# Expert stage: the shared rows of batch 3 are gathered in the `held` tile and added by one accumulating DMA, with the chain's tables and counts redone

A Trainium2 kernel in raw Bass, reviewed for correctness before it was run.

## The reference

~~~python
import numpy as np
import jax
import jax.numpy as jnp
def _softmax(x, axis=-1):
    return jax.nn.softmax(x, axis=axis)
def _gelu(x):
    return jax.nn.gelu(x, approximate=True)
def _silu(x):
    return jax.nn.silu(x)
def _sigmoid(x):
    return jax.nn.sigmoid(x)
def _layernorm(x, axis=-1, eps=1e-05):
    m = jnp.mean(x, axis=axis, keepdims=True)
    v = jnp.var(x, axis=axis, keepdims=True)
    return (x - m) / jnp.sqrt(v + eps)
def _scatter_add(tgt, idx, src, axis=0):
    return tgt.at[idx].add(src)
def _segment_sum(src, seg, n):
    return jax.ops.segment_sum(src, seg, n)
kernel_name = 'mk_xattn_ffn_d1_seqx_r4_fd9c96'
def setup_inputs(seed: int=0):
    np.random.seed(seed)
    _w = jnp.asarray
    def _rec_inputs():
        import jax
        import jax.numpy as jnp
        _rk = jax.random.key(seed)
        x = -0.0005207 + 1.001 * jax.random.normal(jax.random.fold_in(_rk, 1), (4, 512, 512), jnp.float32)
        _lenS = 512 - jax.random.randint(jax.random.fold_in(_rk, 7), (4,), 0, max(1, 512 // 4) + 1, jnp.int32)
        _lenS2 = 512 - jax.random.randint(jax.random.fold_in(_rk, 8), (4,), 0, max(1, 512 // 4) + 1, jnp.int32)
        _ctx_2048P = jax.random.normal(jax.random.fold_in(_rk, 12), (4, 16, 512), jnp.float32)
        _ctx_2048c = jax.random.dirichlet(jax.random.fold_in(_rk, 512), 0.3 * jnp.ones((16,), jnp.float32), (4, 512))
        _ctx_2048t = jnp.einsum('bsk,bkd->bsd', _ctx_2048c, _ctx_2048P)
        _ctx_2048t = _ctx_2048t * jax.lax.rsqrt(jnp.mean(jnp.square(_ctx_2048t)) + 1e-12) * 0.953939
        ctx_2048 = -5.72187e-05 + 0.999849 * (_ctx_2048t + 0.3 * jax.random.normal(jax.random.fold_in(_rk, 612), (4, 512, 512), jnp.float32))
        _validS = jnp.arange(512)[None, :] < _lenS[:, None]
        _validS2 = jnp.arange(512)[None, :] < _lenS2[:, None]
        _causal = jnp.tril(jnp.ones((512, 512), dtype=bool))
        mask_BxSx4224_bf0 = jnp.logical_not(jnp.ones((4, 512, 1056), dtype=bool))
        return (x, ctx_2048, mask_BxSx4224_bf0)
    x, ctx_2048, mask_BxSx4224_bf0 = _rec_inputs()
    def _L0_xattn_setup():
        import jax, jax.numpy as jnp
        import numpy as np
        import math
        DIM = 512
        B, Q_LEN, KV_LEN = (8, 128, 1024)
        key = jax.random.key(seed)
        ks = jax.random.split(key, 8)
        x = jax.random.normal(ks[0], (B, Q_LEN, DIM), dtype=jnp.float32)
        mask = jnp.zeros((B, Q_LEN, KV_LEN + Q_LEN), dtype=bool)
        k_cache = jax.random.normal(ks[1], (B, KV_LEN, DIM), dtype=jnp.float32)
        v_cache = jax.random.normal(ks[2], (B, KV_LEN, DIM), dtype=jnp.float32)
        scale = 1.0 / math.sqrt(DIM)
        wq = jax.random.normal(ks[3], (DIM, DIM), dtype=jnp.float32) * scale
        wk = jax.random.normal(ks[4], (DIM, DIM), dtype=jnp.float32) * scale
        wv = jax.random.normal(ks[5], (DIM, DIM), dtype=jnp.float32) * scale
        wo = jax.random.normal(ks[6], (DIM, DIM), dtype=jnp.float32) * scale
        return {'x': x, 'mask': mask, 'k_cache': k_cache, 'v_cache': v_cache, 'wq': wq, 'wk': wk, 'wv': wv, 'wo': wo}
    _L0_xattn_all = _L0_xattn_setup()
    _L0_xattn_in = {k: v for k, v in _L0_xattn_all.items() if k in ('wq', 'wk', 'wv', 'wo')}
    del _L0_xattn_all
    def _L0_ffn_setup():
        import jax, jax.numpy as jnp
        import numpy as np
        E = 64
        K = 6
        CAP = 128
        SCALE = 1.0
        H = 512
        I = 192
        SI = I * 2
        B, S = (2, 256)
        def _moe(x, gate_w, gate_up_proj, down_proj, shared_gate_w, shared_up_w, shared_down_w):
            b, s, h = x.shape
            T = b * s
            xf = x.reshape(T, h)
            scores = jax.nn.softmax(xf @ gate_w.T, axis=-1)
            topk_w, topk_idx = jax.lax.top_k(scores, K)
            topk_w = topk_w * SCALE
            flat_e = topk_idx.reshape(-1)
            order = jnp.argsort(flat_e)
            sorted_e = flat_e[order]
            sorted_tok = (order // K).astype(jnp.int32)
            sorted_w = topk_w.reshape(-1)[order]
            counts = jnp.zeros((E,), jnp.int32).at[flat_e].add(1)
            offsets = jnp.cumsum(counts) - counts
            pos = jnp.arange(T * K, dtype=jnp.int32) - offsets[sorted_e]
            buf_tok = jnp.full((E, CAP), T, jnp.int32).at[sorted_e, pos].set(sorted_tok, mode='drop')
            buf_w = jnp.zeros((E, CAP), x.dtype).at[sorted_e, pos].set(sorted_w, mode='drop')
            xp = jnp.concatenate([xf, jnp.zeros((1, h), x.dtype)], axis=0)
            gx = xp[buf_tok]
            gu = jnp.einsum('ech,ehi->eci', gx, gate_up_proj)
            g, u = jnp.split(gu, 2, axis=-1)
            hid = jax.nn.silu(g) * u
            eo = jnp.einsum('eci,eih->ech', hid, down_proj) * buf_w[..., None]
            routed = jnp.zeros((T + 1, h), x.dtype).at[buf_tok.reshape(-1)].add(eo.reshape(-1, h))[:T]
            shared = jax.nn.silu(xf @ shared_gate_w.T) * (xf @ shared_up_w.T) @ shared_down_w.T
            return (routed + shared).reshape(b, s, h)
        key = jax.random.key(seed)
        ks = jax.random.split(key, 7)
        x = jax.random.normal(ks[0], (B, S, H), jnp.float32)
        gate_w = jax.random.normal(ks[1], (E, H), jnp.float32) * 0.02
        gate_up_proj = jax.random.normal(ks[2], (E, H, 2 * I), jnp.float32) * 0.02
        down_proj = jax.random.normal(ks[3], (E, I, H), jnp.float32) * 0.02
        shared_gate_w = jax.random.normal(ks[4], (SI, H), jnp.float32) * 0.02
        shared_up_w = jax.random.normal(ks[5], (SI, H), jnp.float32) * 0.02
        shared_down_w = jax.random.normal(ks[6], (H, SI), jnp.float32) * 0.02
        return dict(x=x, gate_w=gate_w, gate_up_proj=gate_up_proj, down_proj=down_proj, shared_gate_w=shared_gate_w, shared_up_w=shared_up_w, shared_down_w=shared_down_w)
    _L0_ffn_all = _L0_ffn_setup()
    _L0_ffn_in = {k: v for k, v in _L0_ffn_all.items() if k in ('gate_w', 'gate_up_proj', 'down_proj', 'shared_gate_w', 'shared_up_w', 'shared_down_w')}
    del _L0_ffn_all
    return {'x': x, 'ctx_2048': ctx_2048, 'mask_BxSx4224_bf0': mask_BxSx4224_bf0, 'L0_xattn_wq': _L0_xattn_in['wq'], 'L0_xattn_wk': _L0_xattn_in['wk'], 'L0_xattn_wv': _L0_xattn_in['wv'], 'L0_xattn_wo': _L0_xattn_in['wo'], 'L0_ffn_gate_w': _L0_ffn_in['gate_w'], 'L0_ffn_gate_up_proj': _L0_ffn_in['gate_up_proj'], 'L0_ffn_down_proj': _L0_ffn_in['down_proj'], 'L0_ffn_shared_gate_w': _L0_ffn_in['shared_gate_w'], 'L0_ffn_shared_up_w': _L0_ffn_in['shared_up_w'], 'L0_ffn_shared_down_w': _L0_ffn_in['shared_down_w']}
def reference(x, ctx_2048, mask_BxSx4224_bf0, L0_xattn_wq, L0_xattn_wk, L0_xattn_wv, L0_xattn_wo, L0_ffn_gate_w, L0_ffn_gate_up_proj, L0_ffn_down_proj, L0_ffn_shared_gate_w, L0_ffn_shared_up_w, L0_ffn_shared_down_w):
    import jax
    import jax.numpy as jnp
    def _L0_xattn_ref(x, mask, k_cache, v_cache, wq, wk, wv, wo):
        import jax, jax.numpy as jnp
        import numpy as np
        import math
        DIM = 512
        B, Q_LEN, KV_LEN = (8, 128, 1024)
        q = jnp.einsum('bsd,ed->bse', x, wq)
        k_new = jnp.einsum('bsd,ed->bse', x, wk)
        v_new = jnp.einsum('bsd,ed->bse', x, wv)
        k = jnp.concatenate([k_cache, k_new], axis=1)
        v = jnp.concatenate([v_cache, v_new], axis=1)
        scale = 1.0 / math.sqrt(q.shape[-1])
        scores = jnp.einsum('bqd,bkd->bqk', q, k) * scale
        attn = jax.nn.softmax(scores, axis=-1)
        out = jnp.einsum('bqk,bkd->bqd', attn, v)
        return jnp.einsum('bqd,ed->bqe', out, wo)
    def _L0_ffn_ref(x, gate_w, gate_up_proj, down_proj, shared_gate_w, shared_up_w, shared_down_w):
        import jax, jax.numpy as jnp
        import numpy as np
        E = 64
        K = 6
        CAP = 128
        SCALE = 1.0
        H = 512
        I = 192
        SI = I * 2
        B, S = (2, 256)
        def _moe(x, gate_w, gate_up_proj, down_proj, shared_gate_w, shared_up_w, shared_down_w):
            b, s, h = x.shape
            T = b * s
            xf = x.reshape(T, h)
            scores = jax.nn.softmax(xf @ gate_w.T, axis=-1)
            topk_w, topk_idx = jax.lax.top_k(scores, K)
            topk_w = topk_w * SCALE
            flat_e = topk_idx.reshape(-1)
            order = jnp.argsort(flat_e)
            sorted_e = flat_e[order]
            sorted_tok = (order // K).astype(jnp.int32)
            sorted_w = topk_w.reshape(-1)[order]
            counts = jnp.zeros((E,), jnp.int32).at[flat_e].add(1)
            offsets = jnp.cumsum(counts) - counts
            pos = jnp.arange(T * K, dtype=jnp.int32) - offsets[sorted_e]
            buf_tok = jnp.full((E, CAP), T, jnp.int32).at[sorted_e, pos].set(sorted_tok, mode='drop')
            buf_w = jnp.zeros((E, CAP), x.dtype).at[sorted_e, pos].set(sorted_w, mode='drop')
            xp = jnp.concatenate([xf, jnp.zeros((1, h), x.dtype)], axis=0)
            gx = xp[buf_tok]
            gu = jnp.einsum('ech,ehi->eci', gx, gate_up_proj)
            g, u = jnp.split(gu, 2, axis=-1)
            hid = jax.nn.silu(g) * u
            eo = jnp.einsum('eci,eih->ech', hid, down_proj) * buf_w[..., None]
            routed = jnp.zeros((T + 1, h), x.dtype).at[buf_tok.reshape(-1)].add(eo.reshape(-1, h))[:T]
            shared = jax.nn.silu(xf @ shared_gate_w.T) * (xf @ shared_up_w.T) @ shared_down_w.T
            return (routed + shared).reshape(b, s, h)
        return _moe(x, gate_w, gate_up_proj, down_proj, shared_gate_w, shared_up_w, shared_down_w)
    x = x + _L0_xattn_ref(_layernorm(x, axis=-1), mask_BxSx4224_bf0, ctx_2048, ctx_2048, L0_xattn_wq, L0_xattn_wk, L0_xattn_wv, L0_xattn_wo)
    x = x + _L0_ffn_ref(_layernorm(x, axis=-1), L0_ffn_gate_w, L0_ffn_gate_up_proj, L0_ffn_down_proj, L0_ffn_shared_gate_w, L0_ffn_shared_up_w, L0_ffn_shared_down_w)
    return x
_drawn_inputs = setup_inputs
def setup_inputs(seed=0):
    import zlib
    import numpy as np
    out = dict(_drawn_inputs(seed))
    spreads = {}
    factors = {'L0_ffn_gate_w': 8.0,
     'L0_ffn_gate_up_proj': 8.0,
     'L0_ffn_down_proj': 8.0,
     'L0_ffn_shared_gate_w': 8.0,
     'L0_ffn_shared_up_w': 8.0,
     'L0_ffn_shared_down_w': 8.0}
    for name, (base, spread) in spreads.items():
        noise = np.random.default_rng([zlib.crc32(name.encode()), seed]).standard_normal(out[name].shape)
        drawn = base * np.exp(spread * noise) if base else spread * noise
        out[name] = jnp.asarray(drawn.astype(out[name].dtype))
    for name, factor in factors.items():
        out[name] = (out[name] * factor).astype(out[name].dtype)
    return out
~~~

## The kernel before

This version passed the check below.

Parts that the change does not touch are left out, as marked.

~~~python
from contextlib import ExitStack
import numpy as np
import concourse.bass as bass
from concourse import mybir
F32 = mybir.dt.float32
F32R = mybir.dt.float32r
BF16 = mybir.dt.bfloat16
I32 = mybir.dt.int32
U32 = mybir.dt.uint32
ALU = mybir.AluOpType
ACT = mybir.ActivationFunctionType
AX = mybir.AxisListType
P = 128
B, S, D = 4, 512, 512
T = B * S
C = D // P
NT = S // P
KV = 2 * S
E, K, CAP = 64, 6, 128
I = 192
SI = 2 * I
EPS = 1e-5
SCALE = float(D) ** -0.5
ROWS = T + CAP
OVER = float(1 << 20)
SQ = 32
QUADS = P // SQ
BANKS = 4
FIRST = [("xnT", i) for i in range(NT)] + [("q", m) for m in range(C)] + [("k", m) for m in range(C)] + [("v", 0)]
# ... lines 30 to 37 left out
GROUPS = {"first": FIRST, True: groups_of(True), False: groups_of(False)}
PER = len(GROUPS[True])
assert PER % BANKS == 0
AT = {key: {name: n for n, name in enumerate(groups)} for key, groups in GROUPS.items()}
SPLIT = {key: [g for g in groups if g[0] in ("xnT", "q", "k", "v", "pT", "av", "x2T")]
         for key, groups in GROUPS.items()}
SPLIT_AT = {key: {name: n for n, name in enumerate(groups)} for key, groups in SPLIT.items()}
FIRST_ITEMS = ["wq'", "wk'", "gate", "ctxT'", "wv'"]
ITEMS = ["ctx", "wo", "ctxT'", "wq'", "wk'", "wv'"]
LAST_ITEMS = ["ctx", "wo", "sg", "su", "sd"]
POINTS = 4 + 3 + 2 * C
AT_ONCE = 4
WSLOT = {"wq'": 0, "wk'": 1, "wv'": 0, "wo": 1}
# ... lines 51 to 62 left out
def attention_and_router(nc, ctx, sem, t, table, x2_rows, second_sum, x2T_kept, kept):
    def sb(name, shape, dt=F32):
        return ctx.enter_context(nc.sbuf_tensor(name, shape, dt))
# ... lines 66 to 142 left out
    bank = ctx.enter_context(nc.psum_tensor("bank", [P, BANKS, 512], F32))
    scores = ctx.enter_context(nc.psum_tensor("scores", [P, 2, KV], F32))
# ... lines 145 to 287 left out
    def clear_sum(sp, b):
        zeros = x2_rows[T:ROWS, :]
        if b == 1:
            sp.wait_ge(pads_stored, 48)
            sp.dma_start(second_sum[T:ROWS, :], zeros).then_inc(kept.sum_cleared, 16)
        half = T // P // 2
        first = LEAD_TILES if b == 1 else half
# ... lines 295 to 297 left out
    def sync(sp, before_last_rows):
        def load_item(b, key, name, source_batch=None):
            n = item_place(b, key, name)
            sp.wait_ge(item_low, n + 1)
# ... lines 302 to 354 left out
        for c in range(C):
            loaded = stage_loaded[0] if c == C - 1 else wq_loaded[c]
            sp.dma_start(to[:, c * D:(c + 1) * D], weight_source["wq'"][:, c * D:(c + 1) * D]).then_inc(loaded, 16)
        for name in FIRST_ITEMS[1:]:
            load_item(0, "first", name, 0)
        sp.wait_ge(const_ready, 1)
        pad_rows = pbuf[:, 0, 0:2 * E]
        zero_rows = pbuf[:, 1, 0:D]
        sp.dma_start(table.rearrange("(s e) b -> s (e b)", s=CAP), pad_rows).then_inc(pads_stored, 16)
        sp.dma_start(x2_rows[T:ROWS, :], zero_rows).then_inc(pads_stored, 16)
        sp.dma_start(t["out"][T:ROWS, :], zero_rows).then_inc(pads_stored, 16)
# ... lines 366 to 565 left out
    def vector(dve, two):
# ... lines 567 to 585 left out
        def first_layernorm():
# ... lines 587 to 593 left out
            def first_variance(i):
                dve.wait_ge(vec_step, stats_made[i])
                link(dve.bn_aggr(mv[:, i, :], stats[:, i, :]))
                dve.tensor_scalar(veps[:, i:i + 1], mv[:, i, 1:2], EPS, None, ALU.add).then_inc(tile_var, 1)
            def first_apply(i):
                dve.wait_ge(tile_rstd, i + 1)
# ... lines 600 to 615 left out
        def variances():
            for i in range(NT):
                last = dve.bn_aggr(mv[:, i, :], stats[:, i, :])
            link(last)
            dve.tensor_scalar(veps[:, :], mv[:, :, 1], EPS, None, ALU.add).then_inc(var_ready, 1)
        def layernorm_apply():
            for i in range(NT):
# ... lines 623 to 635 left out
        def last_routes(b, after):
# ... lines 637 to 648 left out
            link(last)
            dve.tensor_scalar(negtop[:, :], top8[:, :, 0], -1.0, None, ALU.mult).then_inc(negtop_ready, 1)
            for i in range(NT):
                last = dve.max_index(arg8[:, i, :], top8[:, i, :], logits[:, i, :])
# ... lines 653 to 664 left out
            link(dve.tensor_tensor(chosen[:, :, :], third[0], third[1], ALU.add))
            dve.tensor_tensor(chosen_b[:, :, :], chosen[:, :, :], third[2], ALU.add).then_inc(chosen_ready, 1)
            two.dve_hid(dve, 0)
            after(("pos", 0))
# ... lines 669 to 717 left out
        def body(b, more):
# ... lines 719 to 779 left out
            for i in range(NT):
# ... lines 781 to 787 left out
                link(dve.bn_aggr(mv2[:, i, :], stats2[:, i, :]))
                dve.tensor_scalar(veps2[:, i:i + 1], mv2[:, i, 1:2], EPS, None,
                                  ALU.add).then_inc(var_ready, 1)
                if i:
                    second_norm(i - 1)
            if not more:
                second_norm(NT - 1)
                l(*[("x2T", i) for i in range(NT)])
# ... lines 796 to 824 left out
            link(last)
            dve.tensor_scalar(negtop[:, :], top8[:, :, 0], -1.0, None, ALU.mult).then_inc(negtop_ready, 1)
            for i in range(NT):
                last = dve.max_index(arg8[:, i, :], top8[:, i, :], logits[:, i, :])
# ... lines 829 to 834 left out
            hot_of = hot.rearrange("p (i k) e -> p i k e", k=K)
            link(dve.tensor_tensor(hot_of[:, :, 0:3, :], hot_of[:, :, 0:3, :], hot_of[:, :, 3:6, :], ALU.add))
            link(dve.tensor_tensor(hot_of[:, :, 0, :], hot_of[:, :, 0, :], hot_of[:, :, 1, :], ALU.add))
            link(dve.tensor_tensor(chosen[:, :, :], hot_of[:, :, 0, :], hot_of[:, :, 2, :], ALU.add))
            dve.tensor_copy(chosen_b[:, :, :], chosen[:, :, :])
            for i in range(NT):
                link(dve.tensor_tensor(earlier[:, i + 1, :], earlier[:, i, :], chosen[:, i, :], ALU.add))
            dve.nop().then_inc(chosen_ready, 1)
            if more:
# ... lines 844 to 848 left out
            for n in range(2):
# ... lines 850 to 860 left out
                link(dve.scalar_tensor_tensor(out=slotf[:, two, :], in0=posk[:, two, :], scalar=float(E),
                                              in1=argf[:, two, :], op0=ALU.mult, op1=ALU.add))
                dve.tensor_copy(rows[:, two, :, 0], tok[:, two].unsqueeze(2).to_broadcast([P, 2, K]))
                dve.tensor_tensor(rows[:, two, :, 1], e8[:, two, 0:K],
                                  einv[:, two].unsqueeze(2).to_broadcast([P, 2, K]), ALU.mult)
                link(dve.tensor_tensor(slot[:, two, :], slotf[:, two, :], over[:, two, :], ALU.add))
                dve.nop().then_inc(rows_ready, 1)
                if n == 0:
                    maximum(b + 1, 1)
                    block_pair(b + 1)
            dve.tensor_copy(earlier[:, 0, :], earlier[:, NT, :])
            link(dve.tensor_scalar(tok[:, :], tok[:, :], float(S), None, ALU.add))
        dve.nop().then_inc(group_taken, BANKS)
        dve.nop().then_inc(item_low, 2)
# ... lines 875 to 894 left out
    def tensor(pe, two):
        def cols(n, width=P):
            return slice(n * width, (n + 1) * width)
        ALL = slice(None)
        def project(b, key, *groups, pace=False):
            for group in groups:
# ... lines 901 to 907 left out
                chain(key, group, terms, pace)
        def at(operand, *index):
            return tuple(h[index] for h in operand)
        def claim(b, key, group):
            pe.wait_ge(group_taken, place(b, key, group) + 1)
# ... lines 913 to 916 left out
        def chain(key, group, terms, pace):
            for n, (still, moving) in enumerate(terms):
                last = product(pe, bank_of(key, group), still, moving, n == 0, n == len(terms) - 1)
                if pace and n == len(terms) - 2:
                    last.then_inc(paced, 1)
            last.then_inc(group_full, 1)
        def transposes(b, key, group, source):
            claim(b, key, group)
            to = scores[:, group[1] // 2, cols(group[1] % 2, S)] if key == "first" else bank_of(key, group)
            for j in range(4):
                last = pe.transpose(to[:, cols(j)], source[:, cols(j)], ident[:, :])
            last.then_inc(group_full, 1)
        def scores_of(b, i, new_keys=None):
            if i >= 2:
                pe.wait_ge(exp_done, b * NT + i - 1)
            for half_, keys in ((0, ctxT), (1, kT)):
                if half_ and new_keys:
                    new_keys()
                for c in range(C):
                    last = product(pe, scores[:, i % 2, cols(half_, S)], at(qT, ALL, c, cols(i)),
                                   at(keys, ALL, c, ALL), c == 0, c == C - 1)
                    if i >= 2 and c == C - 2:
                        last.then_inc(paced, 1)
            last.then_inc(scores_full, 1)
        def last_routes(b):
# ... lines 942 to 957 left out
            for i in range(NT):
                pos = bank_of(False, ("pos", 0))[:, cols(i, E)]
                pe.matmul(pos, ones[:, :], earlier[:, 0, :], start=True, stop=False)
                for o in range(i):
                    pe.matmul(pos, ones[:, :], chosen_b[:, o, :], start=False, stop=False)
                last = pe.matmul(pos, before[:, :], chosen_b[:, i, :], start=False, stop=True)
            last.then_inc(group_full, 1)
            two.pe_gate(pe, 2)
# ... lines 966 to 986 left out
        def body(b, more):
# ... lines 988 to 1001 left out
            for m in range(C):
                claim(b, more, ("av", m))
                for c in range(2 * C):
                    if m == 0 and c == C:
                        taken(b, more, ("v", C - 1))
                    last = product(pe, bank_of(more, ("av", m)), at(cx if c < C else v, ALL, c % C, cols(m)),
# ... lines 1008 to 1021 left out
            if more:
                pe.wait_ge(xnT_low, (b + 1) * QUADS)
                item(b, more, "wq'")
                project(b, more, ("q", 0), ("q", 1), ("q", 2), ("q", 3))
            if not more:
                item(b, more, "sd")
                two.pe_gate(pe, 0)
# ... lines 1029 to 1055 left out
            for i in range(NT):
# ... lines 1057 to 1059 left out
                pos = bank_of(more, ("pos", i // 2))[:, cols(i % 2, E)]
                pe.matmul(pos, before[:, :], chosen_b[:, i, :], start=True, stop=False)
                last = pe.matmul(pos, ones[:, :], earlier[:, i, :], start=False, stop=True)
                if i % 2:
# ... lines 1064 to 1081 left out
        for turn, (still, moving) in enumerate(((wq[0], xnT[1]), (wq[1], xnT[0]))):
# ... lines 1083 to 1086 left out
            for m in range(C):
                for c in range(C):
                    last = pe.matmul(bank_of("first", ("q", m)), still[:, c, cols(m)], moving[:, c, :],
                                     start=False, stop=turn == 1 and c == C - 1)
                if turn == 1:
                    last.then_inc(group_full, 1)
# ... lines 1093 to 1108 left out
GU = C * 2 * I
HP = 2 * P
ROW = GU + D
RAW = 5
REST = 3
GU_SLOTS = 2
DN_SLOTS = 3
EO = 6
XG = 5
PAIRS = [(b, m) for b in (0, B - 1, *range(1, B - 1)) for m in range(3)]
LEAD_PAIRS = 4
LEAD_TILES = 4
TILES_OF = {b: [(b, i) for i in range(NT)] for b in range(B)}
def shared_events(batches):
    order, tiles = [], list(TILES_OF[0][LEAD_TILES:])
    for b in batches:
        halves = [(side, n) for n, pair in enumerate(PAIRS) if pair[0] == b and n >= LEAD_PAIRS
                  for side in ("gate", "up")]
        while tiles:
            order += [halves.pop(0), ("down", tiles.pop(0))]
        order += halves
        tiles = list(TILES_OF[b])
    return order + [("down", tile) for tile in tiles]
LAST = B - 2
STAGE_EVENTS = shared_events((B - 1, *range(1, LAST)))
TAIL_EVENTS = [(side, n) for n, pair in enumerate(PAIRS) if pair[0] == LAST for side in ("gate", "up")] + \
    [("down", tile) for tile in TILES_OF[LAST]]
EVENTS = STAGE_EVENTS + TAIL_EVENTS
EVENT_AT, BEGUN_AT = {}, {}
for _k, _event in enumerate(STAGE_EVENTS):
    _step = _k * (E - 6) // (len(STAGE_EVENTS) - 1)
    EVENT_AT[_step + (_event[0] != "down")] = _event
    if _event[0] != "down":
        BEGUN_AT[_step] = _event
assert max(EVENT_AT) < E - 4
BEGUN_AT[E - 2], EVENT_AT[E - 1] = TAIL_EVENTS[0], TAIL_EVENTS[0]
for _k, _event in enumerate(TAIL_EVENTS[1:]):
    EVENT_AT[E + _k] = _event
STEPS = max(EVENT_AT) + 2
SPLITS = {}
_at = -1
for _n in range(LEAD_PAIRS - 1, len(PAIRS)):
    _before = PAIRS[(_n // 3 - 1) * 3][0]
    _last_tile = ("down", TILES_OF[_before][-1])
    _at = max(_at + 1, EVENTS.index(_last_tile) if _last_tile in EVENTS else 0)
    if ("up", _n) in EVENTS:
        _at = max(_at, EVENTS.index(("up", _n)))
    SPLITS[EVENTS[_at]] = _n
EVENT_STEP = {event: step for step, event in EVENT_AT.items()}
SETS = [("shared", tile) for tile in TILES_OF[0][:LEAD_TILES]]
for _e in range(E):
    SETS.append(("expert", _e))
    if _e in EVENT_AT and EVENT_AT[_e][0] == "down":
        SETS.append(("shared", EVENT_AT[_e][1]))
HELD = B - 3
CHAIN = [what for what in SETS[LEAD_TILES:] if what[0] == "expert" or what[1][0] != HELD]
CHAIN_NO = {what: q for q, what in enumerate(CHAIN)}
def added_before(q):
    return q // 2 * 16
SETS += [("shared", tile) for tile in TILES_OF[LAST]]
SET_NO = {what: r for r, what in enumerate(SETS)}
assert len(SETS) == E + T // P and len(SETS) % 2 == 0
PIECES = [("gu", 0, 0), ("gu", 0, 1), ("gu", 1, 0), ("gu", 1, 1), ("dn", 0, 0), ("gu", 2, 0), ("gu", 2, 1),
          ("dn", 1, 0), ("dn", 2, 0)]
LEAD = len(PIECES)
for _e in range(3, E):
    PIECES += [("gu", _e, 0), ("gu", _e, 1), ("dn", _e, 0)]
PIECE_NO = {piece: n for n, piece in enumerate(PIECES)}
def experts(nc, ctx, sem, t, table, x2_rows, second_sum, x2T_kept, kept):
    def sb(name, shape, dt=F32):
        return ctx.enter_context(nc.sbuf_tensor(name, shape, dt))
    KB = 256
    HALF = GU // 2
    def halves(t):
        return t[:, 0:HALF], t[:, HALF:GU]
    raw = [sb(f"raw{n}", [P, ROW]) for n in range(2)]
    rest = [sb(f"rest{n}", [P, D]) for n in range(2)] + [kept.rest2]
    gu = [(halves(sb("gu_hi0", [P, GU], F32R)), halves(sb("gu_lo0", [P, GU], F32R)))]
    raw.append(sb("raw2", [P, ROW]))
    xg_below = sb("xg_below", [P, D])
    gu_hi1 = sb("gu_hi1", [P, GU], F32R)
    xg_above = sb("xg_above", [P, D])
    ssilu, shid, products = [], [], []
    for to, name in ((ssilu, "ssilu"), (shid, "shid")):
        for n in range(2):
            sb(f"above_{name}{n}", [P, 3 * D])
            to.append(sb(f"{name}{n}", [P, D])[:, :])
    raw.append(kept.raw3)
    raw.append(sb("raw4", [P, ROW]))
    eo_above = sb("eo_above", [P, D])
    dn_lo2 = sb("dn_lo2", [P, D], F32R)
    gu_lo1 = [sb("gu_lo1_0", [P, HALF], F32R)[:, :]]
    silu = [sb("silu0", [P, KB])]
    dn = [(sb(f"dn_hi{n}", [P, 2 * D], F32R), sb(f"dn_lo{n}", [P, D], F32R)) for n in range(2)]
    gu_lo1.append(sb("gu_lo1_1", [P, HALF], F32R)[:, :])
    silu.append(sb("silu1", [P, KB]))
    gu.append((halves(gu_hi1), gu_lo1))
    for n, above in enumerate((3, 3, 15 - NT, 7)):
        if n == 2:
            held = sb("held", [P, NT, D])
        sb(f"above_product{n}", [P, above * D])
        products.append(sb(f"product{n}", [P, D])[:, :])
    kept.products = products
    xg_here = sb("xg", [P, 3, D])
    xg = [xg_here[:, n, :] for n in range(3)] + [xg_below[:, :], xg_above[:, :]]
    hid = sb("hid", [P, 2, HP])
    hidT = sb("hidT_hi", [P, 2, HP], F32R), sb("hidT_lo", [P, 2, HP], F32R)
    eo_more = sb("eo", [P, 2, D])
    eo = products[2:4] + [eo_more[:, n, :] for n in range(2)] + [products[0], eo_above[:, :]]
    xgT = sb("xgT_hi", [P, 2, D], F32R), sb("xgT_lo", [P, 2, D], F32R)
    dn.append((sb("dn_hi2", [P, 2 * D], F32R), dn_lo2))
    ident, tab, idx_all = kept.ident, kept.tab, kept.idx_all
    ps_hidT = ctx.enter_context(nc.psum_tensor("ps_hidT", [P, 512], F32))
    ps_xgT = ctx.enter_context(nc.psum_tensor("ps_xgT", [P, 512], F32))
    ps_dn = ctx.enter_context(nc.psum_tensor("ps_dn", [P, 2, 512], F32))
    ps_gu = ctx.enter_context(nc.psum_tensor("ps_gu", [P, 2, 512], F32))
    ps_sh = ctx.enter_context(nc.psum_tensor("ps_sh", [P, 2, 512], F32))
# ... lines 1226 to 1247 left out
    eo_ready = sem("eo_ready")
    added = [sem("added0"), sem("added1")]
    second_loaded = sem("second_loaded")
    chains_done = sem("chains_done")
# ... lines 1252 to 1267 left out
    def pair_banks(n):
        return ps_gu if n in (0, 2, len(PAIRS) - 2) else ps_sh
    def banks_before(n):
        return max(0, n - 1) if n < LEAD_PAIRS or n == len(PAIRS) - 1 else n
    def rows_of(table, b):
        return table[b * S:(b + 1) * S, :].rearrange("(i p) d -> p i d", p=P)
    def load_weights(sp, n):
        if n >= RAW:
            sp.wait_ge(weights_split, PIECE_NO["dn", n - RAW, 0] + 1)
        sp.dma_start(raw[n % RAW][:, :], t["expert"][n], max_dma_last_dim=4096).then_inc(raw_loaded[n % RAW], 16)
        if n % 2 == 0:
            if n >= 2 * REST:
                sp.wait_ge(weights_split, PIECE_NO["dn", n - 2 * REST + 1, 0] + 1)
            sp.dma_start(rest[n // 2 % REST][:, :], t["rest"][n // 2]).then_inc(rest_loaded[n // 2 % REST], 16)
    def tile_bank(r):
        if r < len(SETS) - 2:
            return ps_dn[:, r % 2, :]
        return (ps_xgT, ps_hidT)[r - (len(SETS) - 2)][:, :]
    def load_x2T(sp, b):
        for h in range(2):
            to = kept.x2T[b][h].rearrange("p c n -> p (c n)") if b >= 2 else \
                kept.x2T[b][h][:, :, :].rearrange("p c n -> p (c n)")
            sp.dma_start(to.bitcast(F32), x2T_kept[b, h], max_dma_last_dim=4096).then_inc(kept.x2T_loaded[b // 2], 16)
    def before_last_rows(sp):
        sp.wait_ge(kept.slots_free, B)
        sp.dma_start(tab[:, :, :].rearrange("p e b -> p (e b)"),
                     table.rearrange("(s e) b -> s (e b)", s=CAP)).then_inc(kept.tab_loaded, 16)
        sp.wait_ge(kept.group_full, kept.attended)
        load_x2T(sp, 0)
        sp.wait_ge(kept.item_low, kept.shared_split)
        load_weights(sp, 0)
        load_weights(sp, 1)
    def sync(sp):
        sp.wait_ge(kept.group_full, kept.projected)
        load_weights(sp, 2)
        load_weights(sp, 3)
        sp.wait_ge(sup_full, 3)
        load_x2T(sp, 1)
        sp.wait_ge(kept.routed, 1)
        for n in range(4, E):
            load_weights(sp, n)
        sp.wait_ge(sup_full, 6)
        load_x2T(sp, 2)
        out_of_last = rows_of(t["out"], LAST)
        sp.wait_ge(weights_split, len(PIECES))
        sp.wait_ge(chains_done, 1)
        sp.dma_start(held_base, rows_of(t["out"], HELD)).then_inc(held_out_loaded, 16)
        sp.dma_start(base_rows, out_of_last).then_inc(out_loaded, 16)
        for i in range(NT):
            sp.wait_ge(held_added, i + 1)
            sp.dma_start(rows_of(t["out"], HELD)[:, i, :], held_second[:, i, :]).then_inc(tiles_stored, 16)
        for n, tile in enumerate(TILES_OF[LAST]):
            r = SET_NO["shared", tile]
            sp.wait_ge(tile_added, n + 1)
            sp.dma_start(out_of_last[:, tile[1], :], eo[r % EO]).then_inc(tiles_stored, 16)
    second_rows = raw[0][:, :].rearrange("p (i d) -> p i d", d=D)
    base_rows = raw[1][:, :].rearrange("p (i d) -> p i d", d=D)
    held_second = raw[2][:, :].rearrange("p (i d) -> p i d", d=D)
    held_base = raw[3][:, :].rearrange("p (i d) -> p i d", d=D)
    def gpsimd(pool):
        def index(what):
            kind, n = what
            n = n if kind == "expert" else E + n[0] * NT + n[1]
            return bass.IndirectOffsetOnAxis(ap=idx_all[:, n:n + 1], axis=0)
        def gather(e):
            if e >= E:
                return
            if e >= XG:
                pool.wait_ge(xgT_full, e - XG + 1)
            pool.indirect_dma_start(out=xg[e % XG], out_offset=None, in_=x2_rows,
                                    in_offset=index(("expert", e))).then_inc(gathered[e % XG], 16)
        def add_rows(what):
            q = CHAIN_NO[what]
            if q >= 2:
                pool.wait_ge(added[q % 2], added_before(q))
            pool.wait_ge(eo_ready, SET_NO[what] + 1)
            pool.indirect_dma_start(out=(t["out"], second_sum)[q % 2], out_offset=index(what),
                                    in_=eo[(LEAD_TILES + q) % EO], in_offset=None,
                                    compute_op=ALU.add).then_inc(added[q % 2], 16)
        for kind, n, part in PIECES[0:2]:
            pool.wait_ge(weights_high, PIECE_NO[kind, n, part] + 1)
            hi, lo = gu[n]
            pool.tensor_tensor(lo[part], gate_up_of(n, part), hi[part].bitcast(F32), ALU.subtract).then_inc(first_split, 1)
        pool.wait_ge(kept.x2_stored, 16 * NT * B)
        pool.wait_ge(kept.base_stored, 16 * NT * (B + 1))
        pool.wait_ge(kept.idx_ready, 1)
        for e in range(3):
            gather(e)
        pool.wait_ge(kept.sum_cleared, 48)
        for e in range(3, 9):
            gather(e)
        pool.wait_ge(lead_stored, LEAD_TILES * 16)
        for e in range(E):
            gather(e + 9)
            add_rows(("expert", e))
            if e in EVENT_AT and EVENT_AT[e][0] == "down" and EVENT_AT[e][1][0] != HELD:
                add_rows(("shared", EVENT_AT[e][1]))
        def merge(first, past):
            return pool.dma_start(t["out"][first * S:past * S, :], second_sum[first * S:past * S, :],
                                  accum_op=ALU.add, max_dma_last_dim=4 * 2048)
        for n in range(2):
            pool.wait_ge(added[n], added_before(len(CHAIN) + n))
        pool.nop().then_inc(chains_done, 1)
        pool.wait_ge(weights_split, len(PIECES))
        pool.dma_start(held_second, rows_of(second_sum, HELD)).then_inc(held_second_loaded, 16)
        pool.dma_start(second_rows, rows_of(second_sum, LAST)).then_inc(second_loaded, 16)
        merge(0, HELD).then_inc(summed, 16)
        merge(LAST + 1, B).then_inc(summed, 16)
        pool.wait_ge(summed, 32)
        pool.wait_ge(tiles_stored, 2 * 16 * NT)
    def act_weights(act, first, past):
        for kind, n, part in PIECES[first:past]:
            act.wait_ge(raw_loaded[n % RAW], n // RAW * 16 + 16)
            if kind == "gu":
                act.activation(gu[n % GU_SLOTS][0][part], gate_up_of(n, part), ACT.Copy).then_inc(weights_high, 1)
            else:
                hi, (own_rows, _) = dn[n % DN_SLOTS][0], rest_rows(n)
                act.activation(hi[:, 0:D], raw[n % RAW][:, GU:ROW], ACT.Copy)
                act.wait_ge(rest_loaded[n // 2 % REST], n // 2 // REST * 16 + 16)
                act.activation(hi[own_rows, D:2 * D], rest[n // 2 % REST][own_rows, :], ACT.Copy).then_inc(weights_high, 1)
    def act_silu(act, n):
        act.wait_ge(sgate_full, n + 1)
        if n >= 2:
            act.wait_ge(shid_made, n - 1)
        act.activation(ssilu[n % 2], pair_banks(n)[:, 0, :], ACT.Silu).then_inc(ssilu_ready, 1)
    def in_quads(n, ap):
        return ap if PAIRS[n][0] == B - 1 else ap.rearrange("p (a i j) -> p a i j", a=QUADS, i=NT)
    def in_tiles(n, h):
        to = h[:, n % 3, :]
        return to if PAIRS[n][0] == B - 1 else to.rearrange("p (i a j) -> p a i j", a=QUADS, i=NT)
    def act_high(act, n):
        act.wait_ge(shid_made, n + 1)
        act.activation(in_tiles(n, kept.shidT[0]), in_quads(n, shid[n % 2]), ACT.Copy).then_inc(shidT_high, 1)
    def high_xgT(act, e):
        act.wait_ge(xgT_full, e + 1)
        act.activation(xgT[0][:, e % 2, :], ps_xgT[:, :], ACT.Copy).then_inc(xgT_high, 1)
    def act_prologue(act):
        high_xgT(act, 0)
        act_silu(act, 3)
    def scalar(act):
        def high_hidT(e):
            act.wait_ge(hidT_full, e + 1)
            act.activation(hidT[0][:, e % 2, :], ps_hidT[:, 0:HP], ACT.Copy).then_inc(hidT_high, 1)
        def gate(e):
            act.wait_ge(gu_full, e + 1)
            act.activation(silu[e % 2][:, 0:I], ps_gu[:, e % 2, 0:I], ACT.Silu).then_inc(silu_ready, 1)
        def out_rows(what):
            r = SET_NO[what]
            act.wait_ge(dn_full, r + 1)
            if r >= LEAD_TILES and what not in CHAIN_NO:
                act.activation(held[:, what[1][1], :], ps_dn[:, r % 2, :], ACT.Copy).then_inc(eo_ready, 1)
                return
            s = r if r < LEAD_TILES else LEAD_TILES + CHAIN_NO[what]
            if s >= EO + LEAD_TILES:
                act.wait_ge(added[s % 2], added_before(CHAIN_NO[what] - EO + 2))
            elif s >= EO:
                act.wait_ge(lead_stored, LEAD_TILES * 16)
            scale = tab[:, what[1], 1:2] if what[0] == "expert" else 1.0
            act.activation(eo[s % EO], ps_dn[:, r % 2, :], ACT.Copy, scale=scale).then_inc(eo_ready, 1)
        def lead_rows(i):
            out_rows(("shared", (0, i)))
            act.wait_ge(eo_ready, i + 1)
            act.dma_start(second_sum[i * P:(i + 1) * P, :], eo[i]).then_inc(lead_stored, 16)
        lead_rows(0)
        lead_rows(1)
        gate(0)
        high_xgT(act, 1)
        act.wait_ge(kept.routed, 1)
        act_weights(act, 4, 5)
        high_xgT(act, 2)
        act_weights(act, 5, 7)
        gate(1)
        lead_rows(2)
        high_xgT(act, 3)
        high_hidT(0)
        act_weights(act, 7, 8)
        lead_rows(3)
        act_weights(act, 8, LEAD)
        def step(e):
            kind, n = EVENT_AT[e - 1] if e - 1 in EVENT_AT else (None, None)
            if kind == "down" and n[0] != LAST:
                out_rows(("shared", n))
            elif kind == "gate":
                act_silu(act, n)
            if e + 1 < E:
                high_hidT(e + 1)
            if e < E:
                out_rows(("expert", e))
            if e + 3 < E:
                act_weights(act, PIECE_NO["gu", e + 3, 0], PIECE_NO["gu", e + 3, 0] + 1)
            if e + 2 < E:
                gate(e + 2)
            if e + 3 < E:
                act_weights(act, PIECE_NO["gu", e + 3, 1], PIECE_NO["gu", e + 3, 1] + 1)
            if e + 4 < E:
                high_xgT(act, e + 4)
            if (kind, n) in SPLITS:
                act_high(act, SPLITS[kind, n])
            if e + 3 < E:
                act_weights(act, PIECE_NO["dn", e + 3, 0], PIECE_NO["dn", e + 3, 0] + 1)
# ... lines 1468 to 1509 left out
    def vector(dve):
# ... lines 1511 to 1520 left out
        def step(e):
            kind, n = EVENT_AT[e - 1] if e - 1 in EVENT_AT else (None, None)
            if kind == "down" and n[0] == LAST:
                r = SET_NO["shared", n]
                if n[1] == 0:
                    dve.wait_ge(held_second_loaded, 16)
                    dve.wait_ge(held_out_loaded, 16)
                    for i in range(NT):
                        dve.tensor_tensor(held_second[:, i, :], held_second[:, i, :], held_base[:, i, :],
                                          ALU.add).then_inc(held_rows_added, 1)
                    for i in range(NT):
                        dve.wait_ge(held_rows_added, i + 1)
                        dve.tensor_tensor(held_second[:, i, :], held_second[:, i, :], held[:, i, :],
                                          ALU.add).then_inc(held_added, 1)
                    dve.wait_ge(second_loaded, 16)
                    dve.wait_ge(out_loaded, 16)
                    for i in range(NT):
                        dve.tensor_tensor(second_rows[:, i, :], second_rows[:, i, :], base_rows[:, i, :],
                                          ALU.add).then_inc(last_rows_added, 1)
                dve.wait_ge(dn_full, r + 1)
                dve.wait_ge(last_rows_added, n[1] + 1)
                dve.tensor_tensor(eo[r % EO], tile_bank(r), second_rows[:, n[1], :],
                                  ALU.add).then_inc(tile_added, 1)
            if kind == "up":
                dve_hid(dve, n)
# ... lines 1546 to 1561 left out
    def pe_half(pe, n, side, full, chunks=(0, C)):
        b, m = PAIRS[n]
        x = kept.x2T[b]
        out = pair_banks(n)[:, side, :]
        if side == 0 and chunks[0] == 0:
            if b != B - 1 and m == 0:
                pe.wait_ge(kept.x2T_loaded[b // 2], 64 if b == 1 else 32)
            if n == len(PAIRS) - 2:
                pe.wait_ge(hid_made, E)
            elif banks_before(n):
# ... lines 1572 to 1582 left out
    def shared_down(pe, tile):
        b, i = tile
        r = SET_NO["shared", tile]
        if i == 0:
            pe.wait_ge(shidT_low, max(n for n, pair in enumerate(PAIRS) if pair[0] == b) + 1)
        if b == LAST and i == 2:
            pe.wait_ge(xgT_low, E)
        elif b == LAST and i == 3:
            pe.wait_ge(hidT_low, E)
        elif r >= 2:
# ... lines 1593 to 1623 left out
    def tensor(pe):
        def transpose_hidden(e):
# ... lines 1626 to 1630 left out
            last.then_inc(hidT_full, 1)
        def down(e):
            r = SET_NO["expert", e]
            pe.wait_ge(hidT_low, e + 1)
            pe.wait_ge(weights_split, PIECE_NO["dn", e, 0] + 1)
# ... lines 1636 to 1648 left out
        def step(e):
            if e < E:
                down(e)
            if e + 1 < E:
                transpose_hidden(e + 1)
            if e + 2 < E:
                gate_up(pe, e + 2)
            if e + 4 < E:
                rows(pe, e + 4)
            (kind, n), chunks = (None, None), (0, C // 2)
            if e in BEGUN_AT:
                kind, n = BEGUN_AT[e]
            elif e in EVENT_AT:
                (kind, n), chunks = EVENT_AT[e], (C // 2 if e < E else 0, C)
            if kind == "gate":
                pe_gate(pe, n, chunks)
            elif kind == "up":
                pe_up(pe, n, chunks)
            elif kind == "down":
                shared_down(pe, n)
        for e in range(STEPS):
# ... lines 1670 to 1681 left out
def build(nc, t):
    table = nc.dram_tensor("table", (E * CAP, 2), F32, kind="Internal").ap()
    x2_rows = nc.dram_tensor("x2_rows", (ROWS, D), F32, kind="Internal").ap()
    second_sum = nc.dram_tensor("second_sum", (ROWS, D), F32, kind="Internal").ap()
    x2T_kept = nc.dram_tensor("x2T_kept", (B - 1, 2, P, C * S), F32, kind="Internal").ap()
    with ExitStack() as ctx:
        def sem(name):
            return ctx.enter_context(nc.semaphore(name))
        kept = Kept()
        kept.ident = ctx.enter_context(nc.sbuf_tensor("ident", [P, P], F32))
        kept.own = ctx.enter_context(nc.sbuf_tensor("own", [P, T // P], F32))
        kept.slot = ctx.enter_context(nc.sbuf_tensor("slot", [P, NT, K], I32))
        kept.rows = ctx.enter_context(nc.sbuf_tensor("rows", [P, NT, K, 2], F32))
        kept.tab = ctx.enter_context(nc.sbuf_tensor("tab", [P, E, 2], F32))
        kept.idx_all = ctx.enter_context(nc.sbuf_tensor("idx_all", [P, E + T // P], I32))
        kept.raw3 = ctx.enter_context(nc.sbuf_tensor("raw3", [P, ROW], F32))
        kept.rest2 = ctx.enter_context(nc.sbuf_tensor("rest2", [P, D], F32))
        kept.tab_loaded = sem("tab_loaded")
        with ExitStack() as memory:
            one = attention_and_router(nc, memory, sem, t, table, x2_rows, second_sum, x2T_kept, kept)
        with ExitStack() as memory:
            two = experts(nc, memory, sem, t, table, x2_rows, second_sum, x2T_kept, kept)
            block = memory.enter_context(nc.Block())
            @block.sync
# ... lines 1706 to 1724 left out
def kernel(x, ctx_2048, mask_BxSx4224_bf0, L0_xattn_wq, L0_xattn_wk, L0_xattn_wv, L0_xattn_wo,
# ... lines 1726 to 1735 left out
    gate_up = arr(L0_ffn_gate_up_proj).reshape(E, C, P, 2 * I).transpose(0, 2, 1, 3).reshape(E, P, C * 2 * I)
    down = arr(L0_ffn_down_proj)
    arrays = {
        "x": np.ascontiguousarray(arr(x).reshape(T, D)),
# ... lines 1740 to 1748 left out
        "shared_down": chunked(arr(L0_ffn_shared_down_w).T),
        "expert": np.concatenate([gate_up, down[:, 0:P]], axis=2),
        "rest": np.ascontiguousarray(down[:, P:I]).reshape(E // 2, P, D),
    }
    nc = bacc.Bacc("TRN2", target_bir_lowering=False, num_devices=1, dynamic_dma_scratch_size=4096)
    t = {name: nc.dram_tensor(name + "_in", a.shape, mybir.dt.from_np(a.dtype), kind="ExternalInput").ap()
         for name, a in arrays.items()}
    t["out"] = nc.dram_tensor("out_rows", (ROWS, D), F32, kind="ExternalOutput").ap()
# ... lines 1757 to 1760 left out
~~~

## The change

The four shared-expert tiles of batch B-1 no longer go through `eo` and four indirect accumulating DMAs. ScalarE evacuates them into `held`, and once the fourth is there GpSimd adds the whole batch to the output with one plain accumulating DMA. The chain shrinks from 68 to 65 links, `TABLE_OF` records which of the two sums each link goes to, and `added_before` counts from that list. The HELD batch then reuses `held` after waiting for the batch's DMA.

~~~diff
--- before.py
+++ after.py
@@ -1160,12 +1160,14 @@
     SETS.append(("expert", _e))
     if _e in EVENT_AT and EVENT_AT[_e][0] == "down":
         SETS.append(("shared", EVENT_AT[_e][1]))
 HELD = B - 3
-CHAIN = [what for what in SETS[LEAD_TILES:] if what[0] == "expert" or what[1][0] != HELD]
+CHAIN = [what for what in SETS[LEAD_TILES:] if what[0] == "expert" or what[1] == (B - 1, NT - 1)]
 CHAIN_NO = {what: q for q, what in enumerate(CHAIN)}
-def added_before(q):
-    return q // 2 * 16
+BATCH_ADDED = CHAIN_NO["shared", (B - 1, NT - 1)]
+TABLE_OF = [q % 2 for q in range(BATCH_ADDED + 2)] + [q % 2 for q in range(BATCH_ADDED + 1, len(CHAIN) - 1)]
+def added_before(q, table=None):
+    return 16 * TABLE_OF[:q].count(TABLE_OF[q] if table is None else table)
 SETS += [("shared", tile) for tile in TILES_OF[LAST]]
 SET_NO = {what: r for r, what in enumerate(SETS)}
 assert len(SETS) == E + T // P and len(SETS) % 2 == 0
 PIECES = [("gu", 0, 0), ("gu", 0, 1), ("gu", 1, 0), ("gu", 1, 1), ("dn", 0, 0), ("gu", 2, 0), ("gu", 2, 1),
@@ -1338,13 +1340,17 @@
                                     in_offset=index(("expert", e))).then_inc(gathered[e % XG], 16)
         def add_rows(what):
             q = CHAIN_NO[what]
             if q >= 2:
-                pool.wait_ge(added[q % 2], added_before(q))
+                pool.wait_ge(added[TABLE_OF[q]], added_before(q))
             pool.wait_ge(eo_ready, SET_NO[what] + 1)
-            pool.indirect_dma_start(out=(t["out"], second_sum)[q % 2], out_offset=index(what),
-                                    in_=eo[(LEAD_TILES + q) % EO], in_offset=None,
-                                    compute_op=ALU.add).then_inc(added[q % 2], 16)
+            to = (t["out"], second_sum)[TABLE_OF[q]]
+            if what[0] == "shared":
+                pool.dma_start(rows_of(to, B - 1), held[:, :, :], accum_op=ALU.add).then_inc(added[TABLE_OF[q]], 16)
+                return
+            pool.indirect_dma_start(out=to, out_offset=index(what),
+                                    in_=eo[(LEAD_TILES + what[1]) % EO], in_offset=None,
+                                    compute_op=ALU.add).then_inc(added[TABLE_OF[q]], 16)
         for kind, n, part in PIECES[0:2]:
             pool.wait_ge(weights_high, PIECE_NO[kind, n, part] + 1)
             hi, lo = gu[n]
             pool.tensor_tensor(lo[part], gate_up_of(n, part), hi[part].bitcast(F32), ALU.subtract).then_inc(first_split, 1)
@@ -1359,15 +1365,15 @@
         pool.wait_ge(lead_stored, LEAD_TILES * 16)
         for e in range(E):
             gather(e + 9)
             add_rows(("expert", e))
-            if e in EVENT_AT and EVENT_AT[e][0] == "down" and EVENT_AT[e][1][0] != HELD:
+            if e in EVENT_AT and EVENT_AT[e] == ("down", (B - 1, NT - 1)):
                 add_rows(("shared", EVENT_AT[e][1]))
         def merge(first, past):
             return pool.dma_start(t["out"][first * S:past * S, :], second_sum[first * S:past * S, :],
                                   accum_op=ALU.add, max_dma_last_dim=4 * 2048)
         for n in range(2):
-            pool.wait_ge(added[n], added_before(len(CHAIN) + n))
+            pool.wait_ge(added[n], added_before(len(CHAIN), n))
         pool.nop().then_inc(chains_done, 1)
         pool.wait_ge(weights_split, len(PIECES))
         pool.dma_start(held_second, rows_of(second_sum, HELD)).then_inc(held_second_loaded, 16)
         pool.dma_start(second_rows, rows_of(second_sum, LAST)).then_inc(second_loaded, 16)
@@ -1413,14 +1419,17 @@
             act.activation(silu[e % 2][:, 0:I], ps_gu[:, e % 2, 0:I], ACT.Silu).then_inc(silu_ready, 1)
         def out_rows(what):
             r = SET_NO[what]
             act.wait_ge(dn_full, r + 1)
-            if r >= LEAD_TILES and what not in CHAIN_NO:
+            if r >= LEAD_TILES and what[0] == "shared":
+                if what[1] == (HELD, 0):
+                    act.wait_ge(added[TABLE_OF[BATCH_ADDED]], added_before(BATCH_ADDED) + 16)
                 act.activation(held[:, what[1][1], :], ps_dn[:, r % 2, :], ACT.Copy).then_inc(eo_ready, 1)
                 return
-            s = r if r < LEAD_TILES else LEAD_TILES + CHAIN_NO[what]
+            s = r if r < LEAD_TILES else LEAD_TILES + what[1]
             if s >= EO + LEAD_TILES:
-                act.wait_ge(added[s % 2], added_before(CHAIN_NO[what] - EO + 2))
+                before = CHAIN_NO["expert", what[1] - EO]
+                act.wait_ge(added[TABLE_OF[before]], added_before(before) + 16)
             elif s >= EO:
                 act.wait_ge(lead_stored, LEAD_TILES * 16)
             scale = tab[:, what[1], 1:2] if what[0] == "expert" else 1.0
             act.activation(eo[s % EO], ps_dn[:, r % 2, :], ACT.Copy, scale=scale).then_inc(eo_ready, 1)
~~~

## The check

The check is the build for the chip, then a run in the instruction-level simulator with its race detector on. The run must end, and the outputs must be finite and agree with the reference within bounds. The ways it can end:

A. it passes
B. a data race: two accesses to the same memory (SBUF, PSUM or DRAM) that nothing orders, a PSUM bank conflict among them
C. a semaphore race: a wait that different increments can meet, or an increment or clear that is not ordered with a wait and can change what the wait sees
D. deadlock or hang: instructions wait on each other for ever, whether the build finds the cycle, the simulator stops, or the run times out
E. NaN or inf turns up in an output or on the way
F. wrong values: finite, but they differ from the reference by more than the check allows
G. a read of memory that was never written or still holds another tile's data, or an access out of bounds
H. the build refuses the kernel: no space, an operand or instruction that the hardware rules do not allow, or a check of the builder such as low-precision accumulation
I. the chip stops the program with an error

## The review, before the run

**Event schedule.** `STAGE_EVENTS` has 18 entries and a step of `k*58//17`.
- Batch 3 downs fall at PE steps 17, 23, 30 and 37. Batch 1 downs fall at 47, 51, 54 and 58.
- Batch 1's gate and up halves (pairs 6 to 8) begin at steps 13, 20, 27, 34, 40 and 44. The last ends at 45.

**Chain counts: safe.**
- Expert e has q=e up to 37, the batch is q=38, and later experts have q=e+1. `TABLE_OF` has 40+25=65 entries.
- The batch goes to table 0, and experts 38 and 39 both go to table 1. The totals are 32 and 33 adds, so the final waits are 512 and 528.
- `added_before(len(CHAIN), n)` does not index past the list, because `table` is given.
- Each add waits for every earlier add on its own semaphore, so no two in flight share one.

**`eo` slots: safe.** Writer and reader both use `(LEAD_TILES + e) % EO`. The writer waits for expert e-6's own add. The DVE tail writes come after `chains_done`.

**`held` between its two batches: safe.** The DMA waits on `eo_ready` at the set number of (3,3), which covers all four evacuations. `(HELD, 0)` waits for `added[0]` >= 304+16=320. The next table 0 add is expert 40, and it waits for the same 320.

**Deadlock: none found.** The batch add needs only PE step 37 and ACT step 38. ACT's new wait is at step 48.

**The DMA itself: plausible.** It is fp32, issued from GpSimd, in 2 KiB runs with 512 row pieces. That is the shape of the `held_second` load. The DMA page's rule that accumulates must not overlap other accesses to their bytes is kept.

**The bytes under `held`: least trust.** `held` used to be written first at ACT step 48. It is now written at steps 18, 24, 31 and 38. The phase-two allocation deliberately overlays phase-one memory, and the `above_*` tensors are gaps over data that is still live.

In units of D floats, the phase-one data live in phase two is:
- shared weights `sg`, `su`, `sd`, high and low: 6 × 3 = 18;
- `shidT`, high and low: 2 × 3 = 6;
- `x2T`, two sets (batches 0/1 and 2/3, as the reload waits on `sup_full` 3 and 6 suggest), high and low: 4 × 4 = 16.

That makes 40. The gaps are 4×3 + 3 + 3 + 11 + 7 = 36, and `held` supplies the other 4 (`15 - NT`). Phase two plus `kept` is about 108 D, near 218 KiB. The SBUF page gives 224 KiB, less the 4 KiB scratch here, so the live data has nowhere else to be.

`held` therefore appears to lie on one 4 D block that is live for part of the stage. The shared weights, `shidT` and the batch 2 `x2T` are needed into the tail, so under the old passing code only the batch 0/1 `x2T` fits. The gap pattern agrees: 4, 4, then 4+3 and 4+3. That reads as two whole `x2T` tensors, then two 8 D tensors holding the sliced `x2T` and `shidT`. `load_x2T` likewise treats b<2 as whole tensors and b>=2 as slices.

Old code wrote `held` after step 45, when batch 1's `x2T` was dead. Now tile (3,0) overwrites chunk 0 after gate 6 and before up 6. The later tiles replace chunks 1 to 3 before gate 7, up 7 and gate 8 have finished with them. Nothing reloads the set after `load_x2T(sp, 1)`.

**Race or wrong values.** Earlier PE reads precede each write through `dn_full`. Later reads follow it: ACT runs `high_hidT(e + 1)` after the `held` write, and PE's `down` waits on `hidT_low`, at least one step before the next half begins. The accesses are ordered, so a race detector can stay silent. Batch 1's shared gate and up products then use finite batch 3 output rows as activations, and 512 output rows are wrong by far more than rounding.

The phase-one allocation is not shown, so the overlay is inferred from sizes.

A 0.16, B 0.10, C 0.02, D 0.03, E 0.02, F 0.60, G 0.04, H 0.02, I 0.01
Forecast: F.

## The result

The version read memory that it had not written, or went out of bounds.

~~~text
RuntimeError: Attempt to read data for sbuf tensor v_hi (id: 26) accessed memory that's potentially conflicting with
  - held (line 1181, 
~~~

## The repair

A later version passed the same check. Against the failing version:

~~~diff
--- before.py
+++ after.py
@@ -1199,21 +1199,23 @@
     raw.append(sb("raw4", [P, ROW]))
     eo_above = sb("eo_above", [P, D])
     dn_lo2 = sb("dn_lo2", [P, D], F32R)
     gu_lo1 = [sb("gu_lo1_0", [P, HALF], F32R)[:, :]]
     silu = [sb("silu0", [P, KB])]
     dn = [(sb(f"dn_hi{n}", [P, 2 * D], F32R), sb(f"dn_lo{n}", [P, D], F32R)) for n in range(2)]
     gu_lo1.append(sb("gu_lo1_1", [P, HALF], F32R)[:, :])
     silu.append(sb("silu1", [P, KB]))
     gu.append((halves(gu_hi1), gu_lo1))
-    for n, above in enumerate((3, 3, 15 - NT, 7)):
+    for n, above in enumerate((3, 3, 15 - 3 * NT, 7)):
         if n == 2:
             held = sb("held", [P, NT, D])
+            sb("above_batch_tiles", [P, NT * D])
+            batch_tiles = sb("batch_tiles", [P, NT, D])
         sb(f"above_product{n}", [P, above * D])
         products.append(sb(f"product{n}", [P, D])[:, :])
     kept.products = products
     xg_here = sb("xg", [P, 3, D])
     xg = [xg_here[:, n, :] for n in range(3)] + [xg_below[:, :], xg_above[:, :]]
     hid = sb("hid", [P, 2, HP])
     hidT = sb("hidT_hi", [P, 2, HP], F32R), sb("hidT_lo", [P, 2, HP], F32R)
     eo_more = sb("eo", [P, 2, D])
     eo = products[2:4] + [eo_more[:, n, :] for n in range(2)] + [products[0], eo_above[:, :]]
@@ -1303,18 +1305,19 @@
         sp.wait_ge(kept.group_full, kept.projected)
         load_weights(sp, 2)
         load_weights(sp, 3)
         sp.wait_ge(sup_full, 3)
         load_x2T(sp, 1)
         sp.wait_ge(kept.routed, 1)
         for n in range(4, E):
             load_weights(sp, n)
         sp.wait_ge(sup_full, 6)
+        sp.wait_ge(added[TABLE_OF[BATCH_ADDED]], added_before(BATCH_ADDED) + 16)
         load_x2T(sp, 2)
         out_of_last = rows_of(t["out"], LAST)
         sp.wait_ge(weights_split, len(PIECES))
         sp.wait_ge(chains_done, 1)
         sp.dma_start(held_base, rows_of(t["out"], HELD)).then_inc(held_out_loaded, 16)
         sp.dma_start(base_rows, out_of_last).then_inc(out_loaded, 16)
         for i in range(NT):
             sp.wait_ge(held_added, i + 1)
             sp.dma_start(rows_of(t["out"], HELD)[:, i, :], held_second[:, i, :]).then_inc(tiles_stored, 16)
@@ -1339,19 +1342,19 @@
             pool.indirect_dma_start(out=xg[e % XG], out_offset=None, in_=x2_rows,
                                     in_offset=index(("expert", e))).then_inc(gathered[e % XG], 16)
         def add_rows(what):
             q = CHAIN_NO[what]
             if q >= 2:
                 pool.wait_ge(added[TABLE_OF[q]], added_before(q))
             pool.wait_ge(eo_ready, SET_NO[what] + 1)
             to = (t["out"], second_sum)[TABLE_OF[q]]
             if what[0] == "shared":
-                pool.dma_start(rows_of(to, B - 1), held[:, :, :], accum_op=ALU.add).then_inc(added[TABLE_OF[q]], 16)
+                pool.dma_start(rows_of(to, B - 1), batch_tiles[:, :, :], accum_op=ALU.add).then_inc(added[TABLE_OF[q]], 16)
                 return
             pool.indirect_dma_start(out=to, out_offset=index(what),
                                     in_=eo[(LEAD_TILES + what[1]) % EO], in_offset=None,
                                     compute_op=ALU.add).then_inc(added[TABLE_OF[q]], 16)
         for kind, n, part in PIECES[0:2]:
             pool.wait_ge(weights_high, PIECE_NO[kind, n, part] + 1)
             hi, lo = gu[n]
             pool.tensor_tensor(lo[part], gate_up_of(n, part), hi[part].bitcast(F32), ALU.subtract).then_inc(first_split, 1)
         pool.wait_ge(kept.x2_stored, 16 * NT * B)
@@ -1415,21 +1418,20 @@
             act.wait_ge(hidT_full, e + 1)
             act.activation(hidT[0][:, e % 2, :], ps_hidT[:, 0:HP], ACT.Copy).then_inc(hidT_high, 1)
         def gate(e):
             act.wait_ge(gu_full, e + 1)
             act.activation(silu[e % 2][:, 0:I], ps_gu[:, e % 2, 0:I], ACT.Silu).then_inc(silu_ready, 1)
         def out_rows(what):
             r = SET_NO[what]
             act.wait_ge(dn_full, r + 1)
             if r >= LEAD_TILES and what[0] == "shared":
-                if what[1] == (HELD, 0):
-                    act.wait_ge(added[TABLE_OF[BATCH_ADDED]], added_before(BATCH_ADDED) + 16)
-                act.activation(held[:, what[1][1], :], ps_dn[:, r % 2, :], ACT.Copy).then_inc(eo_ready, 1)
+                to = held if what[1][0] == HELD else batch_tiles
+                act.activation(to[:, what[1][1], :], ps_dn[:, r % 2, :], ACT.Copy).then_inc(eo_ready, 1)
                 return
             s = r if r < LEAD_TILES else LEAD_TILES + what[1]
             if s >= EO + LEAD_TILES:
                 before = CHAIN_NO["expert", what[1] - EO]
                 act.wait_ge(added[TABLE_OF[before]], added_before(before) + 16)
             elif s >= EO:
                 act.wait_ge(lead_stored, LEAD_TILES * 16)
             scale = tab[:, what[1], 1:2] if what[0] == "expert" else 1.0
             act.activation(eo[s % EO], ps_dn[:, r % 2, :], ACT.Copy, scale=scale).then_inc(eo_ready, 1)
~~~

## Which parts matter

Each of these was run through the same check:

- only the part of the repair at lines 1208 to 1211 (from `for n, above in enumerate((3, 3, 15 - NT, 7)):`) of the failing version: read memory that it had not written, or went out of bounds, as before
- only the part of the repair at lines 1312 to 1312 (from `load_x2T(sp, 2)`) of the failing version: read memory that it had not written, or went out of bounds, as before
- the repair without its part at lines 1312 to 1312 (from `load_x2T(sp, 2)`) of the failing version: passed the check
- the repair without its part at lines 1348 to 1348 (from `pool.dma_start(rows_of(to, B - 1), held[:, :, :], accum_op=ALU.add).th`) of the failing version: read memory that it had not written, or went out of bounds ("RuntimeError: Attempt to read data for sbuf tensor held (id: 96) accessed memory that's potentially conflicting with /   - v_hi (line 65, ")
- the repair without its part at lines 1424 to 1426 (from `if what[1] == (HELD, 0):`) of the failing version: read memory that it had not written, or went out of bounds, as before

## Why

**The fault.** The failing version sends the four shared tiles of batch 3 into `held` with `act.activation(held[:, what[1][1], :], ps_dn[:, r % 2, :], ACT.Copy)`. Before the change `held` took only the tiles of batch `HELD`, which is batch 1.

The message names the two owners of the bytes. Line 1181 is the `return` of `sb` in `experts`. Line 65, printed for `v_hi` in one of the part runs, is the `return` of `sb` in `attention_and_router`. That first allocation's `ExitStack` closes before `experts` allocates, so `held` lies over `v_hi`.

**The order of events.** An event of `STAGE_EVENTS` falls at step `k*58//17`.
- `("down", (3, 0))` is k=5, at PE step 17. ScalarE evacuates it in its step 18.
- The other batch 3 tiles are at PE steps 23, 30 and 37.
- The gate and up halves of batch 1 begin at 13, 20, 27, 34, 40 and 44.
- Batch 1's own tiles begin at 47, so the old code first wrote `held` at ScalarE step 48, after those halves.

The new code writes `held` from step 18. A later read through `v_hi` then meets bytes that `held` has taken, and the simulator refuses it. The timing fits `v_hi` holding one half of batch 1's `x2T`, with `("up", 6)` at step 20 as the first later reader. The lines that bind `kept.x2T` are left out, and the message does not name the reading instruction, so that is inference.

**What the part runs show.**
- With the rest of the repair but the DMA still reading `held`, the conflict reverses: a read of `held` meets `v_hi`. Batch 3's tiles no longer write `held` there, so `v_hi` still owns the bytes when the batch is added.
- With the evacuation still going to `held`, the run fails as before. Its message is not printed. That variant also reads `batch_tiles` unwritten, so which refusal came first is not settled.
- The allocation alone fails as before, because nothing uses the new tensor.
- The wait before `load_x2T(sp, 2)` alone fails as before, and the repair without that wait passes.

**What cures it.** Three edits work together: the new `batch_tiles`, the evacuation `to = held if what[1][0] == HELD else batch_tiles`, and the DMA from `batch_tiles`. `held` is again written only by batch 1's tiles. This is a cure as far as the check shows: no read is refused any more, and the outputs passed the comparison.

The space comes from an existing gap. With NT=4 the old layout was 4+11=15 units of D from `held` to `product2`. The new one is 4+4+4+3=15, so no later tensor moves. The repair without the evacuation's part or without the DMA's part fails; the repair without the allocation was not run, and the name would be undefined.

**What has nothing to do with it.** Dropping the `(HELD, 0)` wait only follows from `held` no longer being used twice. The wait for `added` in `sync` is not needed for the check. By count it looks already implied:
- `load_x2T(sp, 2)` stands after `load_weights(sp, 63)`, which waits for expert 58's `dn` piece to be split.
- ScalarE prepares that piece in step 55, after evacuating expert 46.
- That evacuation waits for expert 40's add, which itself waits for `added[0]` at 320, and 320 includes the batch's DMA.

This assumes that `weights_split` follows `weights_high`, whose lines are left out. That `batch_tiles` lies on bytes which `load_x2T(sp, 2)` refills is also inferred.

The chain's new counts and `TABLE_OF` are in the passing version unchanged.

## On a chip

It would very likely do harm: a chip has no record of which tensor name owns bytes, so ScalarE's rows would replace live data and later products would use finite wrong operands with no error. This rests on the code's overlay and on the tool message; no chip run is shown, and the use of `v_hi` as batch 1's activations is inferred.

## The review in hindsight

The review named the cause: `held`, now written at steps 18, 24, 31 and 38 instead of 48, lies on first-stage data still in use. The deciding steps were the event schedule worked out in numbers and the match of the `above_*` gaps with the sizes of what stays live. Its identification of that data as batch 0/1 `x2T` fits the runs, though the tool names only `v_hi`.

The letter was wrong: it gave F 0.60 and G 0.04. The sentence "The accesses are ordered, so a race detector can stay silent" is not contradicted by the run. The step that went wrong came after it, where the review went straight to "512 output rows are wrong". That assumed the read itself would be let through.

The code's two allocations and the tool message show two names for the same bytes. One comes from the first `with ExitStack() as memory:` and one from `experts`, and the later product would read through the older handle after the newer one had written. That is the description in letter G, "still holds another tile's data", and it holds however well the accesses are ordered. Asking which handle last wrote the bytes would have moved the forecast.

## What to carry to other kernels

When a buffer that overlays an earlier stage's memory gets a new, earlier first write, find the last reader of the bytes beneath it, compare the two steps in numbers, and look for the wait that orders the write after that read. Waits between the buffer's own two uses say nothing about the older owner. A well-ordered overwrite through another tensor name is refused here when a matmul next reads those bytes through the older name, unless they were first written again through the older name; the refusal comes before any values are compared.
